# A change to a kernel

A Trainium2 kernel in Tile for eight cores. Each change is traced through the code before it is run; then its result is given, and at the end why.

## The reference

~~~python
import numpy as np
import jax
import jax.numpy as jnp
def _softmax(x, axis=-1):
    return jax.nn.softmax(x, axis=axis)
def _gelu(x):
    return jax.nn.gelu(x, approximate=True)
def _silu(x):
    return jax.nn.silu(x)
def _sigmoid(x):
    return jax.nn.sigmoid(x)
def _layernorm(x, axis=-1, eps=1e-05):
    m = jnp.mean(x, axis=axis, keepdims=True)
    v = jnp.var(x, axis=axis, keepdims=True)
    return (x - m) / jnp.sqrt(v + eps)
def _scatter_add(tgt, idx, src, axis=0):
    return tgt.at[idx].add(src)
def _segment_sum(src, seg, n):
    return jax.ops.segment_sum(src, seg, n)
kernel_name = 'mk_seq_preln_d1_jaxref_r8_7f64cf'
def setup_float32(seed: int=0):
    np.random.seed(seed)
    _w = jnp.asarray
    def _L0_attn_setup():
        import jax, jax.numpy as jnp
        import numpy as np
        B, S, D, H = (2, 256, 256, 16)
        HD = D // H
        def _alibi_slopes(num_heads):
            ratio = 2.0 ** (-8.0 / num_heads)
            return ratio ** jnp.arange(1, num_heads + 1, dtype=jnp.float32)
        key = jax.random.key(0)
        ks = jax.random.split(key, 9)
        sd = 1.0 / np.sqrt(D)
        inp = {'x': jax.random.normal(ks[0], (B, S, D), dtype=jnp.float32)}
        for i, name in enumerate(['Wq', 'Wk', 'Wv', 'Wo']):
            inp[name] = jax.random.normal(ks[1 + i], (D, D), dtype=jnp.float32) * sd
        for i, name in enumerate(['bq', 'bk', 'bv', 'bo']):
            inp[name] = jax.random.normal(ks[5 + i], (D,), dtype=jnp.float32) * 0.02
        return inp
    _L0_attn_in = _L0_attn_setup()
    def _L0_ffn_setup():
        import jax, jax.numpy as jnp
        import numpy as np
        EPS = 1e-08
        def _quantize(w):
            gamma = jnp.mean(jnp.abs(w))
            return jnp.clip(jnp.round(w / (gamma + EPS)), -1.0, 1.0)
        def _bitlinear(x, w):
            return jnp.matmul(x, _quantize(w).T)
        key = jax.random.key(0)
        k1, k2, k3, k4 = jax.random.split(key, 4)
        d, h = (256, 704)
        x = jax.random.normal(k1, (4, 256, d), dtype=jnp.float32)
        w1 = jax.random.normal(k2, (h, d), dtype=jnp.float32)
        w2 = jax.random.normal(k3, (h, d), dtype=jnp.float32)
        w3 = jax.random.normal(k4, (d, h), dtype=jnp.float32)
        return {'x': x, 'w1': w1, 'w2': w2, 'w3': w3}
    _L0_ffn_in = _L0_ffn_setup()
    _d = {'L0_attn_x': _L0_attn_in['x'], 'L0_attn_Wq': _L0_attn_in['Wq'], 'L0_attn_bq': _L0_attn_in['bq'], 'L0_attn_Wk': _L0_attn_in['Wk'], 'L0_attn_bk': _L0_attn_in['bk'], 'L0_attn_Wv': _L0_attn_in['Wv'], 'L0_attn_bv': _L0_attn_in['bv'], 'L0_attn_Wo': _L0_attn_in['Wo'], 'L0_attn_bo': _L0_attn_in['bo'], 'L0_ffn_w1': _L0_ffn_in['w1'], 'L0_ffn_w2': _L0_ffn_in['w2'], 'L0_ffn_w3': _L0_ffn_in['w3']}
    _x0 = _d['L0_attn_x']
    _d['L0_attn_x'] = jax.random.normal(jax.random.fold_in(jax.random.key(0), 1), (1, 2048, 256), dtype=_x0.dtype)
    del _x0
    return _d
def reference_float32(L0_attn_x, L0_attn_Wq, L0_attn_bq, L0_attn_Wk, L0_attn_bk, L0_attn_Wv, L0_attn_bv, L0_attn_Wo, L0_attn_bo, L0_ffn_w1, L0_ffn_w2, L0_ffn_w3):
    def _L0_attn_ref(x, Wq, bq, Wk, bk, Wv, bv, Wo, bo):
        import jax, jax.numpy as jnp
        import numpy as np
        B, S, D, H = (2, 256, 256, 16)
        HD = D // H
        def _alibi_slopes(num_heads):
            ratio = 2.0 ** (-8.0 / num_heads)
            return ratio ** jnp.arange(1, num_heads + 1, dtype=jnp.float32)
        b, s, d = x.shape
        def proj(W, bias):
            return (x @ W + bias).reshape(b, s, H, HD).transpose(0, 2, 1, 3)
        q, k, v = (proj(Wq, bq), proj(Wk, bk), proj(Wv, bv))
        scores = jnp.einsum('bhqd,bhkd->bhqk', q, k) / jnp.sqrt(jnp.float32(HD))
        distances = jnp.arange(1 - s, 1, dtype=jnp.float32)
        bias = _alibi_slopes(H)[None, :, None, None] * distances[None, None, None, :]
        scores = scores + bias
        causal = jnp.tril(jnp.ones((s, s), dtype=bool))[None, None]
        scores = jnp.where(causal, scores, jnp.finfo(scores.dtype).min)
        attn = jax.nn.softmax(scores, axis=-1)
        ctx = jnp.einsum('bhqk,bhkd->bhqd', attn, v)
        ctx = ctx.transpose(0, 2, 1, 3).reshape(b, s, d)
        return ctx @ Wo + bo
    def _L0_ffn_ref(x, w1, w2, w3):
        import jax, jax.numpy as jnp
        import numpy as np
        EPS = 1e-08
        def _quantize(w):
            gamma = jnp.mean(jnp.abs(w))
            return jnp.clip(jnp.round(w / (gamma + EPS)), -1.0, 1.0)
        def _bitlinear(x, w):
            return jnp.matmul(x, _quantize(w).T)
        x1 = _bitlinear(x, w1)
        x2 = _bitlinear(x, w2)
        hidden = jax.nn.sigmoid(x1) * x2
        return _bitlinear(hidden, w3)
    x = L0_attn_x
    x = x + _L0_attn_ref(_layernorm(x, axis=-1), L0_attn_Wq, L0_attn_bq, L0_attn_Wk, L0_attn_bk, L0_attn_Wv, L0_attn_bv, L0_attn_Wo, L0_attn_bo)
    x = x + _L0_ffn_ref(_layernorm(x, axis=-1), L0_ffn_w1, L0_ffn_w2, L0_ffn_w3)
    return x
_drawn_inputs = setup_float32
def setup_float32(seed=0):
    import zlib
    import numpy as np
    out = dict(_drawn_inputs(seed))
    spreads = {}
    factors = {'L0_attn_bq': 6.572, 'L0_attn_bk': 8.0}
    for name, (base, spread) in spreads.items():
        noise = np.random.default_rng([zlib.crc32(name.encode()), seed]).standard_normal(out[name].shape)
        drawn = base * np.exp(spread * noise) if base else spread * noise
        out[name] = jnp.asarray(drawn.astype(out[name].dtype))
    for name, factor in factors.items():
        out[name] = (out[name] * factor).astype(out[name].dtype)
    return out
def setup_inputs():
    return {k: jnp.asarray(v).astype(jnp.bfloat16) for k, v in setup_float32(0).items()}
def reference(**inputs):
    out = reference_float32(**{k: v.astype(jnp.float32) for k, v in inputs.items()})
    return jax.tree.map(lambda v: v.astype(jnp.bfloat16), out)
~~~

## The kernel

This version passes the check below.

~~~python
import contextlib
import numpy as np
import ml_dtypes
import concourse.bass as bass
from concourse import mybir
BF = mybir.dt.bfloat16
F32 = mybir.dt.float32
I32 = mybir.dt.int32
ALU = mybir.AluOpType
ACTF = mybir.ActivationFunctionType
AX = mybir.AxisListType
S, D, H, HD = 2048, 256, 16, 16
NCH, CH = 4, 512
FF = 704
GROUPS = [list(range(8))]
def input_shard_spec():
    return {}
def _split_bf16(v, n):
    out = []
    r = np.asarray(v, np.float64)
    for _ in range(n):
        a = r.astype(ml_dtypes.bfloat16)
        out.append(a)
        r = r - a.astype(np.float64)
    return out
def _tables():
    j = np.arange(S)
    ka = np.zeros((2, 2, 32, S), ml_dtypes.bfloat16)
    qa = np.zeros((8, 2, 2, 32, S), ml_dtypes.bfloat16)
    for e in (16, 17):
        ka[:, :, e] = 128 * (j // 128)
        ka[:, :, e + 2] = j % 128
    ka[:, :, 20:23] = 1.0
    for c in range(8):
        for h in range(2):
            s = np.float32(2.0 ** (-8.0 / H)) ** np.float32(2 * c + h + 1)
            shi, slo = _split_bf16(s, 2)
            su = float(shi) + float(slo)
            qa[c, :, h, 16] = qa[c, :, h, 18] = shi
            qa[c, :, h, 17] = qa[c, :, h, 19] = slo
            for k, part in enumerate(_split_bf16(-su * j, 3)):
                qa[c, :, h, 20 + k] = part
    ident = np.eye(128, dtype=np.float32)
    p = np.arange(128)
    tri = np.where(p[:, None] > p[None, :], -1e30, 0.0)
    cst = np.concatenate([ident, tri], 1).astype(ml_dtypes.bfloat16)
    return ka.reshape(128, S), qa.reshape(8, 128, S), cst
def kernel(tc, ins, outs):
    nc = tc.nc
    x = ins["L0_attn_x"][0]
    out = outs[0][0]
    ka_np, qa_np, cst_np = _tables()
    ka_d = nc.inline_tensor(ka_np, name="t_ka")
    qa_d = nc.inline_tensor(qa_np, name="t_qa")
    cst_d = nc.inline_tensor(cst_np, name="t_cst")
    pid = nc.partition_id()
    def own(ap):
        return ap[bass.ds(pid, 1)].squeeze(0)
    with contextlib.ExitStack() as st:
        con = st.enter_context(tc.tile_pool(name="con", bufs=1))
        wk = st.enter_context(tc.tile_pool(name="wk", bufs=2))
        pP = st.enter_context(tc.tile_pool(name="pP", bufs=5))
        psc = st.enter_context(tc.psum_pool(name="psc", bufs=3))
        pctx = st.enter_context(tc.psum_pool(name="pctx", bufs=1))
        pm = st.enter_context(tc.psum_pool(name="pm", bufs=1))
        def ct(shape, dt, name):
            return con.tile(shape, dt, name=name)
        xg = [ct([128, 2, 512], BF, f"xg{c}") for c in range(2)]
        xg2 = ct([128, 2, 2, 512], BF, "xg2")
        gsum = ct([1, 8, 4], F32, "gsum")
        w12g = ct([128, 8, 2, 2, 88], BF, "w12g")
        w3g = ct([128, 8, 6, 32], BF, "w3g")
        cA = ct([128, 2, 128], BF, "cA")
        cB = [ct([128, 2, 64], BF, f"cB{c}") for c in range(2)]
        oA = ct([128, 8, D], BF, "oA")
        oB = [ct([64, 8, D], BF, f"oB{c}") for c in range(2)]
        shared = [t[:] for t in [xg[1], xg2, gsum, w12g, w3g, cA, oA] + cB + oB]
        st.enter_context(tc.manual_schedule())
        cc = st.enter_context(tc.collective(replica_groups=GROUPS, sems=11, shared_outs=shared))
        sem = dict(zip(("x1", "x2", "ws", "w", "c0", "c1", "c2", "c3", "oA", "oB0", "oB1"), cc.sems))
        nc.scalar.preload_act_table_set("natural_log_exp_and_others")
        xo = [ct([128, D], BF, f"xo{a}") for a in range(2)]
        xown = own(x.rearrange("(c s p) d -> s c p d", s=8, p=64))
        xl = ct([128, 4, D], BF, "xl")
        nc.sync.dma_start(out=xl[:], in_=x[0:CH].rearrange("(t p) d -> p t d", p=128))
        nc.scalar.dma_start(out=xo[0][0:64], in_=xown[1])
        wst = ct([128, 3, 2, 32], BF, "wst")
        wsrc = [own(ins[n].rearrange("(k p) (s e) -> s p k e", p=128, s=8)) for n in ("L0_attn_Wq", "L0_attn_Wk", "L0_attn_Wv")]
        cst = ct([128, 256], BF, "cst")
        ident = cst[:, 0:128]
        tri = cst[:, 128:256]
        bst = ct([1, 2, 32], BF, "bst")
        ka = [ct([128, CH], BF, f"ka{c}") for c in range(NCH)]
        qa = [ct([128, CH], BF, f"qa{c}") for c in range(NCH)]
        qsrc = own(qa_d)
        def load_aug(c):
            nc.sync.dma_start(out=ka[c][:], in_=ka_d[:, c * CH:(c + 1) * CH])
            nc.sync.dma_start(out=qa[c][:], in_=qsrc[:, c * CH:(c + 1) * CH])
        w12s = ct([128, 2, D], BF, "w12s")
        w3s = ct([32, FF], BF, "w3s")
        for c2 in range(2):
            nc.sync.dma_start(out=xo[1][64 * c2:64 * c2 + 64], in_=xown[2 + c2])
        nc.scalar.dma_start(out=cst[:], in_=cst_d[:, :])
        nc.sync.dma_start(out=wst[:, 1], in_=wsrc[1])
        nc.sync.dma_start(out=wst[:, 0], in_=wsrc[0])
        for q, n in enumerate(("L0_attn_bq", "L0_attn_bk")):
            nc.sync.dma_start(out=bst[:, q], in_=own(ins[n].rearrange("(s o e) -> s o e", s=8, o=1)))
        load_aug(0)
        nc.sync.dma_start(out=wst[:, 2], in_=wsrc[2])
        for i, n in enumerate(("L0_ffn_w1", "L0_ffn_w2")):
            nc.sync.dma_start(out=w12s[0:88, i], in_=own(ins[n].rearrange("(s p) d -> s p d", s=8)))
        nc.sync.dma_start(out=w3s[:], in_=own(ins["L0_ffn_w3"].rearrange("(s p) f -> s p f", s=8)))
        load_aug(1)
        load_aug(2)
        nc.sync.dma_start(out=xo[0][64:128], in_=xown[0])
        wo = ct([128, 2, D], BF, "wo")
        for h in range(2):
            nc.sync.dma_start(out=wo[:, h], in_=ins["L0_attn_Wo"].rearrange("(r h e) d -> h r e d", r=8, h=2)[h])
        load_aug(3)
        bvt = ct([128, 2], BF, "bvt")
        for h in range(2):
            nc.sync.dma_start(out=bvt[:, h:h + 1], in_=ins["L0_attn_bv"].rearrange("(r h e o) -> h r e o", r=8, h=2, o=1)[h])
        bo = ct([1, D], BF, "bo")
        nc.sync.dma_start(out=bo[:], in_=ins["L0_attn_bo"].rearrange("(o d) -> o d", o=1))
        xB = ct([64, 2, D], BF, "xB")
        for c2 in range(2):
            nc.sync.dma_start(out=xB[:, c2], in_=xown[2 + c2])
        eps = ct([128, 1], F32, "eps")
        nc.gpsimd.memset(eps[:], 1e-5)
        wqk = ct([128, 2, 2, 2, 2, 32], BF, "wqk")
        nc.gpsimd.memset(wqk[:], 0.0)
        brow = ct([1, 2, 2, 2, 32], BF, "brow")
        nc.gpsimd.memset(brow[:], 0.0)
        vaug = [ct([128, 4, 2, 17], BF, f"vaug{c}") for c in range(NCH)]
        for c in range(NCH):
            nc.gpsimd.memset(vaug[c][:], 1.0)
        ones = ct([128, 128], BF, "ones")
        nc.gpsimd.memset(ones[:], 1.0)
        onesf = ct([128, 128], F32, "onesf")
        nc.gpsimd.memset(onesf[:], 1.0)
        wab = ct([128, 4], F32, "wab")
        nc.gpsimd.memset(wab[:], 0.0)
        QT = [ct([128, CH], BF, f"QT{c}") for c in range(NCH)]
        KT = [ct([128, CH], BF, f"KT{c}") for c in range(NCH)]
        bqk = ct([128, 2], F32, "bqk")
        xnTo = [ct([128, 2, 2, 64], BF, f"xnTo{a}") for a in range(2)]
        xnt = [ct([128, D], BF, f"xn{a}") for a in range(2)]
        stt = ct([128, 6, 6], F32, "stt")
        mv = ct([128, 6, 2], F32, "mv")
        rs = ct([128, 6, 2], F32, "rs")
        xnl = ct([128, 4, D], BF, "xnl")
        nmr = ct([128, 2], F32, "nmr")
        def stats(i, src):
            P = src.shape[0]
            nc.vector.bn_stats(out=stt[0:P, i], in_=src)
            nc.vector.bn_aggr(out=mv[0:P, i], in_=stt[0:P, i])
        def rstd(a, b):
            P = 64 if a == 4 else 128
            nc.scalar.activation(rs[0:P, a:b, 0], mv[0:P, a:b, 1], ACTF.Ln, bias=eps[0:P])
            nc.scalar.activation(rs[0:P, a:b, 1], rs[0:P, a:b, 0], ACTF.Exp, scale=-0.5)
        def apply(eng, i, src, dst):
            P = dst.shape[0]
            eng.tensor_scalar(out=dst, in0=src, scalar1=mv[0:P, i, 0:1], scalar2=rs[0:P, i, 1:2], op0=ALU.subtract, op1=ALU.mult)
        def ln_first():
            for t in range(4):
                stats(t, xl[:, t])
            rstd(0, 4)
            stats(4, xo[0][0:64])
            rstd(4, 5)
            apply(nc.vector, 0, xl[:, 0], xnl[:, 0])
            nc.vector.scalar_tensor_tensor(out=nmr[:], in0=mv[:, 2:4, 0], scalar=-1.0, in1=rs[:, 2:4, 1], op0=ALU.mult, op1=ALU.mult)
            apply(nc.vector, 1, xl[:, 1], xnl[:, 1])
            apply(nc.vector, 4, xo[0][0:64], xnt[0][0:64])
            for t in (2, 3):
                nc.scalar.activation(xnl[:, t], xl[:, t], ACTF.Identity, bias=nmr[:, t - 2:t - 1], scale=rs[:, t, 1:2])
            for q in (1, 0):
                for r in range(2):
                    nc.vector.tensor_scalar(out=wqk[:, q, :, r, :, 0:16], in0=wst[:, q].rearrange("p k (h e) -> p k h e", h=2), scalar1=0.25 if q == 0 else 1.0, scalar2=None, op0=ALU.mult)
                    nc.gpsimd.tensor_copy(out=brow[:, q, r, :, 0:16], in_=bst[:, q].rearrange("p (h e) -> p h e", h=2))
            stats(5, xo[1][:])
            rstd(5, 6)
            nc.scalar.preload_act_table_set("exp_and_others")
            tps = psc.tile([128, 2, 1024], BF, name="tpx", tag="sc")
            for t in range(4):
                for k in range(2):
                    nc.tensor.transpose(tps[:, k, t * 128:(t + 1) * 128], xnl[:, t, k * 128:(k + 1) * 128], ident)
                warm(1)
            for k in range(2):
                nc.vector.tensor_copy(out=xg[0][:, k], in_=tps[:, k, 0:512])
            bias_cols()
            warm(2)
            apply(nc.vector, 5, xo[1][:], xnt[1][:])
        def ln_send(a):
            P = (64, 128)[a]
            tp = pm.tile([128, 2, P], BF, name="tp", tag="m")
            for k in range(2):
                nc.tensor.transpose(tp[:, k], xnt[a][0:P, k * 128:(k + 1) * 128], ident[0:P, 0:P])
            if a == 0:
                nc.vector.tensor_copy(out=xnTo[0][:, 1], in_=tp[:])
                cc.remote_dma_broadcast_einops(xg[1][:], xnTo[0][:, 1], remote_sem=sem["x1"], repeat="R p k f -> S p k (R f)")
                cc.wait_inc(sem["x1"], 16, acquire=[xg[1][:]])
            else:
                nc.vector.tensor_copy(out=xnTo[1][:].rearrange("p c k r -> p k c r"), in_=tp[:].rearrange("p k (c r) -> p k c r", c=2))
                cc.remote_dma_broadcast_einops(xg2[:].rearrange("p c k r -> p (c k) r"), xnTo[1][:].rearrange("p c k r -> p (c k) r"), remote_sem=sem["x2"], repeat="R p k f -> S p k (R f)")
                cc.wait_inc(sem["x2"], 16, acquire=[xg2[:]])
        def xnT(c, k):
            return xg[c][:, k] if c < 2 else xg2[:, c - 2, k]
        def bias_cols():
            pb = pm.tile([128, 2], F32, name="pb", tag="m")
            for q in range(2):
                nc.tensor.matmul(pb[:, q:q + 1], lhsT=brow[:, q].rearrange("p a b c -> p (a b c)"), rhs=ones[0:1, 0:1], start=True, stop=True)
            nc.vector.tensor_scalar(out=bqk[:, 0:1], in0=pb[:, 0:1], scalar1=0.25, scalar2=None, op0=ALU.mult)
            nc.vector.tensor_copy(out=bqk[:, 1:2], in_=pb[:, 1:2])
        def proj_first():
            pk = psc.tile([128, 512], F32, name="pk", tag="sc")
            pq = psc.tile([128, 512], F32, name="pq", tag="sc")
            for t, aug in ((pk, ka[0]), (pq, qa[0])):
                nc.tensor.matmul(t[:], lhsT=ident, rhs=aug[:], start=True, stop=False)
            for k in range(2):
                for t, q in ((pk, 1), (pq, 0)):
                    nc.tensor.matmul(t[:], lhsT=wqk[:, q, k].rearrange("p a b c -> p (a b c)"), rhs=xnT(0, k), start=False, stop=(k == 1))
            for a, b in ((0, 128), (128, 512)):
                nc.scalar.activation(KT[0][:, a:b], pk[:, a:b], ACTF.Identity, bias=bqk[:, 1:2])
            nc.vector.tensor_scalar(out=QT[0][:], in0=pq[:], scalar1=bqk[:, 0:1], scalar2=None, op0=ALU.add)
        def proj(c, q):
            ps = pm.tile([128, 512], F32, name="psm", tag="m")
            for k in range(2):
                nc.tensor.matmul(ps[:], lhsT=wqk[:, q, k].rearrange("p a b c -> p (a b c)"), rhs=xnT(c, k), start=(k == 0), stop=(k == 1))
            dst, aug = (KT[c], ka[c]) if q else (QT[c], qa[c])
            nc.vector.scalar_tensor_tensor(out=dst[:], in0=ps[:], scalar=bqk[:, q:q + 1], in1=aug[:], op0=ALU.add, op1=ALU.add)
        def proj_v(c):
            pv = pm.tile([128, 4, 32], F32, name="pv", tag="m")
            for t in range(4):
                for k in range(2):
                    nc.tensor.matmul(pv[:, t], lhsT=xnT(c, k)[:, 128 * t:128 * t + 128], rhs=wst[:, 2, k], start=(k == 0), stop=(k == 1))
            nc.vector.tensor_copy(out=vaug[c][:, :, :, 0:16], in_=pv[:].rearrange("p t (h e) -> p t h e", h=2))
        wth = ct([128, 8], F32, "wth")
        I16 = mybir.dt.int16
        wa12 = ct([88, 2 * D], BF, "wa12")
        wa3 = ct([32, FF], BF, "wa3")
        def w_sum0():
            for d_, s_ in ((wa12[:], w12s[0:88].rearrange("p i d -> p (i d)")), (wa3[:], w3s[:])):
                nc.vector.tensor_scalar(out=d_.bitcast(I16), in0=s_.bitcast(I16), scalar1=0x7FFF, scalar2=None, op0=ALU.bitwise_and)
        def w_sum1():
            pa = pm.tile([128, 4], F32, name="pa", tag="m")
            for i in range(2):
                for k in range(2):
                    nc.tensor.matmul(pa[:, i:i + 1], lhsT=wa12[:, i * D + 128 * k:i * D + 128 * k + 128], rhs=ones[0:88, 0:1], start=(k == 0), stop=(k == 1), skip_group_check=True)
            for m in range(6):
                n = 128 if m < 5 else 64
                nc.tensor.matmul(pa[0:n, 2:3], lhsT=wa3[:, 128 * m:128 * m + n], rhs=ones[0:32, 0:1], start=(m == 0), stop=(m == 5), skip_group_check=True)
            nc.vector.tensor_copy(out=wab[:, 0:3], in_=pa[:, 0:3])
        def w_sum2():
            ps = pm.tile([1, 4], F32, name="ps1", tag="m")
            nc.tensor.matmul(ps[:], lhsT=onesf[:, 0:1], rhs=wab[:], start=True, stop=True)
            ws = ct([1, 4], F32, "ws")
            nc.vector.tensor_copy(out=ws[:], in_=ps[:])
            cc.remote_dma_broadcast_einops(gsum[:], ws[:], remote_sem=sem["ws"], repeat="R p f -> S p R f")
            cc.wait_inc(sem["ws"], 16, acquire=[gsum[:]])
        gsr = ct([1, 4], F32, "gsr")
        def w_thr0():
            nc.vector.tensor_reduce(out=gsr[:], in_=gsum[:].rearrange("p r f -> p f r"), axis=AX.X, op=ALU.add)
        def w_thr1():
            ps = pm.tile([128, 4], F32, name="ps2", tag="m")
            nc.tensor.matmul(ps[:], lhsT=onesf[0:1, :], rhs=gsr[:], start=True, stop=True)
            nc.vector.tensor_scalar(out=wth[:, 0:3], in0=ps[:, 0:3], scalar1=1.0 / (FF * D), scalar2=1e-8, op0=ALU.mult, op1=ALU.add)
            nc.vector.tensor_scalar(out=wth[:, 3:6], in0=wth[:, 0:3], scalar1=-0.5, scalar2=None, op0=ALU.mult)
            nc.vector.tensor_scalar(out=wth[:, 0:3], in0=wth[:, 0:3], scalar1=0.5, scalar2=None, op0=ALU.mult)
        w12q = ct([88, 2, D], BF, "w12q")
        w3q = ct([32, FF], BF, "w3q")
        w3r = ct([32, FF], BF, "w3r")
        tmp = ct([88, 2, D], BF, "wtmp")
        tmp3 = ct([32, FF], BF, "wtmp3")
        def w_quant(which):
            for i, (s_, t_, d_, P) in enumerate(((w12s[0:88, 0], tmp[:, 0], w12q[:, 0], 88), (w12s[0:88, 1], tmp[:, 1], w12q[:, 1], 88), (w3s[:], tmp3[:], w3r[:], 32))):
                if i not in which:
                    continue
                nc.vector.tensor_scalar(out=t_, in0=s_, scalar1=wth[0:P, 3 + i:4 + i], scalar2=None, op0=ALU.is_lt)
                nc.vector.scalar_tensor_tensor(out=d_, in0=s_, scalar=wth[0:P, i:i + 1], in1=t_, op0=ALU.is_gt, op1=ALU.subtract)
            if 2 in which:
                for a, b, m in ((0, 80, 5), (80, 88, 1)):
                    dv = w3q[:, 8 * a:8 * b].rearrange("p (m r e) -> p r m e", m=m, r=8)
                    nc.gpsimd.tensor_copy(out=dv, in_=w3r[:].rearrange("p (r h) -> p r h", r=8)[:, :, a:b].rearrange("p r (m e) -> p r m e", m=m))
        w12o = ct([128, 2, 2, 88], BF, "w12o")
        w3o = ct([128, 6, 32], BF, "w3o")
        def w_tr():
            tp = pm.tile([128, 2, 2, 88], BF, name="tpw", tag="m")
            for k in range(2):
                for i in range(2):
                    nc.tensor.transpose(tp[:, k, i], w12q[:, i, k * 128:(k + 1) * 128], ident[0:88, 0:88])
            nc.vector.tensor_copy(out=w12o[:], in_=tp[:])
        def w_tr3():
            tp = pm.tile([128, 6, 32], BF, name="tpv", tag="m")
            for m in range(6):
                n = 16 if m < 5 else 8
                nc.tensor.transpose(tp[0:8 * n, m], w3q[:, 128 * m:128 * m + 8 * n], ident[0:32, 0:32])
            nc.vector.tensor_copy(out=w3o[:, 0:5], in_=tp[:, 0:5])
            nc.vector.tensor_copy(out=w3o[0:64, 5], in_=tp[0:64, 5])
            cc.remote_dma_broadcast_einops(w12g[:].rearrange("p s k i h -> p s (k i h)"), w12o[:].rearrange("p k i h -> p (k i h)"), remote_sem=sem["w"], repeat="R p f -> S p R f")
            cc.remote_dma_broadcast_einops(w3g[:].rearrange("p s m d -> p s (m d)"), w3o[:].rearrange("p m d -> p (m d)"), remote_sem=sem["w"], repeat="R p f -> S p R f")
            cc.wait_inc(sem["w"], 32, acquire=[w12g[:], w3g[:]])
        w12T = ct([128, 2, 2, FF], BF, "w12T")
        def w_local():
            for k in range(2):
                for i in range(2):
                    nc.gpsimd.tensor_copy(out=w12T[:, k, i, 0:640].rearrange("p (m r e) -> p r m e", m=5, r=8), in_=w12g[:, :, k, i, 0:80].rearrange("p r (m e) -> p r m e", m=5))
                    nc.gpsimd.tensor_copy(out=w12T[:, k, i, 640:704].rearrange("p (r e) -> p r e", r=8), in_=w12g[:, :, k, i, 80:88])
        nc.gpsimd.memset(w3o[64:128, 5], 0.0)
        xbA = ct([128, D], F32, "xbA")
        xbB = ct([64, 2, D], F32, "xbB")
        def resid():
            bvb = ct([128, 2, 128], BF, "bvb")
            for h in range(2):
                nc.vector.tensor_scalar(out=bvb[:, h], in0=ones[:], scalar1=bvt[:, h:h + 1], scalar2=None, op0=ALU.mult)
            pb = pm.tile([128, D], F32, name="pbb", tag="m")
            nc.tensor.matmul(pb[:], lhsT=bvb[:, 0], rhs=wo[:, 0], start=True, stop=False)
            nc.tensor.matmul(pb[:], lhsT=bvb[:, 1], rhs=wo[:, 1], start=False, stop=False)
            nc.tensor.matmul(pb[:], lhsT=ones[0:1, :], rhs=bo[:], start=False, stop=True)
            nc.vector.tensor_tensor(out=xbA[:], in0=xo[0][:], in1=pb[:], op=ALU.add)
            for c in range(2):
                nc.vector.tensor_tensor(out=xbB[:, c], in0=xB[:, c], in1=pb[0:64], op=ALU.add)
        glist = []
        for c in range(NCH):
            banks = []
            for kb in range(4 * c):
                for h in range(2):
                    banks.append([(h, kb, 0)])
            for h in range(2):
                banks.append([(h, 4 * c, 0)])
            for h in range(2):
                banks.append([(h, 4 * c + 1, 128), (h, 4 * c + 3, 384)])
            for h in range(2):
                banks.append([(h, 4 * c + 2, 256)])
            gs = [banks[i:i + 2] for i in range(0, len(banks), 2)]
            for i, g in enumerate(gs):
                glist.append((c, g, i == 0, i == len(gs) - 1))
        G = len(glist)
        sct, ptt, cxt = {}, {}, {}
        def scores(gis):
            for gi in gis:
                c, g, _, _ = glist[gi]
                sc = sct[gi] = psc.tile([128, 2, 512], F32, name="sc", tag="sc")
                for b, pieces in enumerate(g):
                    off = 0
                    for (h, kb, q0) in pieces:
                        if kb >= 4 * c:
                            nc.tensor.matmul(sc[:, b, off:off + 128], lhsT=ident, rhs=tri, start=off == 0, stop=False, skip_group_check=True)
                        off += 512 - q0
            for gi in gis:
                c, g, _, _ = glist[gi]
                sc = sct[gi]
                for b, pieces in enumerate(g):
                    off = 0
                    for (h, kb, q0) in pieces:
                        n = 512 - q0
                        rg = (kb % 2) * 2 + h
                        pr = slice(32 * rg, 32 * rg + 32)
                        nc.tensor.matmul(sc[:, b, off:off + n], lhsT=KT[kb // 4][pr, (kb % 4) * 128:(kb % 4 + 1) * 128], rhs=QT[c][pr, q0:512], start=kb < 4 * c, stop=True, skip_group_check=True, tile_position=(32 * rg, 0))
                        off += n
        def expo(gi):
            g = glist[gi][1]
            w = sum(512 - q0 for (_, _, q0) in g[0])
            pt = ptt[gi] = pP.tile([128, 2, 512], BF, name="pt")
            nc.scalar.activation(pt[:, :, 0:w], sct[gi][:, :, 0:w], ACTF.Exp)
        def av(gi):
            c, g, first, last = glist[gi]
            if first:
                cxt[c] = pctx.tile([128, 4, 2, 32], F32, name="cx")
            cx = cxt[c]
            for b, pieces in enumerate(g):
                off = 0
                for (h, kb, q0) in pieces:
                    for t in range(q0 // 128, 4):
                        nc.tensor.matmul(cx[:, t, h, 0:17], lhsT=ptt[gi][:, b, off:off + 128], rhs=vaug[kb // 4][:, kb % 4, h], start=first, stop=last, skip_group_check=True)
                        first = False
                        off += 128
            if last:
                normalise(c)
        cT = [ct([32, 512], BF, f"cT{c}") for c in range(NCH)]
        def normalise(c):
            cx = cxt[c]
            rz = wk.tile([128, 4, 2, 1], F32, name="rz")
            cn = wk.tile([128, 4, 2, 16], BF, name="cn")
            if c < NCH - 1:
                cs = wk.tile([128, 4, 2, 17], F32, name="cs")
                nc.vector.tensor_copy(out=cs[:], in_=cx[:, :, :, 0:17])
            else:
                cs = cx
            nc.vector.reciprocal(out=rz[:], in_=cs[:, :, :, 16:17])
            nc.vector.tensor_tensor(out=cn[:], in0=cs[:, :, :, 0:16], in1=rz[:].broadcast_to([128, 4, 2, 16]), op=ALU.mult)
            def rest():
                tp = pm.tile([32, 512], BF, name="tpc", tag="m")
                for t in range(4):
                    nc.tensor.transpose(tp[:, t * 128:(t + 1) * 128], cn[:, t].rearrange("p h e -> p (h e)"), ident)
                nc.vector.tensor_copy(out=cT[c][:], in_=tp[:])
                dst = cA[:, :, 64 * (1 - c):64 * (2 - c)] if c < 2 else cB[c - 2][:]
                for h in range(2):
                    cc.remote_dma_broadcast_einops(dst[:, h], cT[c][16 * h:16 * h + 16], remote_sem=sem[f"c{c}"], rearrange="R p (S f) -> S (R p) f")
                cc.wait_inc(sem[f"c{c}"], 32, acquire=[dst])
            pending.append(rest)
        pending = []
        def ffn_steps(P, cl, xb, oall, osem, stores, tail):
            S_ = {}
            nm = osem
            def s_wo():
                po = pm.tile([P, D], F32, name="po", tag="m")
                for h in range(2):
                    nc.tensor.matmul(po[:], lhsT=cl[:, h], rhs=wo[:, h], start=(h == 0), stop=(h == 1))
                y = S_["y"] = ct([P, D], F32, "y" + nm)
                nc.vector.tensor_tensor(out=y[:], in0=po[:], in1=xb, op=ALU.add)
                stt = ct([P, 6], F32, "st" + nm)
                mv = ct([P, 2], F32, "mv" + nm)
                sm = ct([P, 4], F32, "sm" + nm)
                nc.vector.bn_stats(out=stt[:], in_=y[:])
                nc.vector.bn_aggr(out=mv[:], in_=stt[:])
                r = sm[:, 1:2]
                if tail:
                    nc.scalar.activation(sm[:, 0:1], mv[:, 1:2], ACTF.Ln, bias=eps[0:P])
                    nc.scalar.activation(r, sm[:, 0:1], ACTF.Exp, scale=-0.5)
                    nc.scalar.preload_act_table_set("exp_and_others")
                else:
                    nc.vector.tensor_scalar(out=sm[:, 0:1], in0=mv[:, 1:2], scalar1=1e-5, scalar2=None, op0=ALU.add)
                    ri = r.bitcast(I32)
                    nc.vector.tensor_scalar(out=sm[:, 2:3], in0=sm[:, 0:1], scalar1=-0.5, scalar2=None, op0=ALU.mult)
                    nc.vector.tensor_scalar(out=ri, in0=sm[:, 0:1].bitcast(I32), scalar1=1, scalar2=None, op0=ALU.logical_shift_right)
                    nc.vector.tensor_scalar(out=ri, in0=ri, scalar1=-1.0, scalar2=float(0x5F3759DF), op0=ALU.mult, op1=ALU.add)
                    for _ in range(2):
                        nc.vector.tensor_scalar(out=sm[:, 3:4], in0=r, scalar1=r, scalar2=sm[:, 2:3], op0=ALU.mult, op1=ALU.mult)
                        nc.vector.tensor_scalar(out=r, in0=sm[:, 3:4], scalar1=1.5, scalar2=r, op0=ALU.add, op1=ALU.mult)
                xn2 = S_["xn2"] = ct([P, D], BF, "xn2" + nm)
                nc.vector.tensor_scalar(out=xn2[:], in0=y[:], scalar1=mv[:, 0:1], scalar2=r, op0=ALU.subtract, op1=ALU.mult)
            def s_tr():
                tp = pm.tile([128, 2, P], BF, name="tp2", tag="m")
                for k in range(2):
                    nc.tensor.transpose(tp[:, k], S_["xn2"][:, k * 128:(k + 1) * 128], ident[0:P, 0:P])
                x2T = S_["x2T"] = ct([128, 2, P], BF, "x2T" + nm)
                nc.vector.tensor_copy(out=x2T[:], in_=tp[:])
                S_["th"] = ct([128, 6, P], F32, "th" + nm)
                S_["hd"] = ct([128, 6, P], BF, "hd" + nm)
            def mm1(i, ms):
                f = pm.tile([128, len(ms), P], F32, name="f", tag="m") if not (tail and i == 1) else pctx.tile([128, len(ms), P], F32, name="f2", tag="cx")
                for j, m in enumerate(ms):
                    n = 16 if m < 5 else 8
                    for k in range(2):
                        nc.tensor.matmul(f[0:8 * n, j], lhsT=w12T[:, k, i, 128 * m:128 * m + 8 * n], rhs=S_["x2T"][:, k], start=(k == 0), stop=(k == 1))
                return f
            def parts(ms):
                full = [m for m in ms if m < 5]
                r = [(128, slice(full[0], full[-1] + 1), slice(0, len(full)))]
                if 5 in ms:
                    r.append((64, slice(5, 6), slice(len(full), len(full) + 1)))
                return r
            def s_f1(ms):
                f = mm1(0, ms)
                for (pp, a, b) in parts(ms):
                    nc.scalar.activation(S_["th"][0:pp, a], f[0:pp, b], ACTF.Tanh, scale=0.5)
            def s_f2(ms):
                f = mm1(1, ms)
                for (pp, a, b) in parts(ms):
                    nc.vector.scalar_tensor_tensor(out=S_["hd"][0:pp, a], in0=S_["th"][0:pp, a], scalar=1.0, in1=f[0:pp, b], op0=ALU.add, op1=ALU.mult)
            def s_o():
                p2 = pm.tile([P, D], F32, name="p2", tag="m")
                for m in range(6):
                    pp = 128 if m < 5 else 64
                    nc.tensor.matmul(p2[:], lhsT=S_["hd"][0:pp, m], rhs=w3g[0:pp, :, m], start=(m == 0), stop=(m == 5))
                ob = ct([P, D], BF, "ob" + nm)
                nc.vector.scalar_tensor_tensor(out=ob[:], in0=p2[:], scalar=0.5, in1=S_["y"][:], op0=ALU.mult, op1=ALU.add)
                cc.remote_dma_broadcast_einops(oall[:], ob[:], remote_sem=sem[osem], repeat="R p f -> S p R f")
                cc.wait_inc(sem[osem], 16, acquire=[oall[:]])
                for c, a in stores:
                    nc.sync.dma_start(out=out[c * CH:(c + 1) * CH, :].rearrange("(r p) d -> p r d", r=8), in_=oall[a:a + 64])
            if P == 128:
                mid = [lambda ms=ms, f=f: f(ms) for ms in ((0, 1, 2), (3, 4, 5)) for f in (s_f1, s_f2)]
            else:
                mid = [lambda: s_f1(range(6)), lambda: s_f2(range(6))]
            return [s_wo, s_tr] + mid + [s_o]
        fA = ffn_steps(128, cA, xbA[:], oA, "oA", ((1, 0), (0, 64)), False)
        fB = ffn_steps(64, cB[0], xbB[:, 0], oB[0], "oB0", ((2, 0),), False)
        fC = ffn_steps(64, cB[1], xbB[:, 1], oB[1], "oB1", ((3, 0),), True)
        def flush():
            while pending:
                pending.pop(0)()
        zz = ct([128, 512], BF, "zz")
        nc.vector.memset(zz[:], 0.0)
        def warm(n):
            w = pctx.tile([128, 512], F32, name="warm", tag="cx")
            for i in range(n):
                nc.tensor.matmul(w[:], lhsT=zz[:, 0:128], rhs=zz[:], start=True, stop=True)
        warm(14)
        ln_first()
        P = lambda c, q: (lambda: proj(c, q))
        V = lambda c: (lambda: proj_v(c))
        proj_first()
        ln_send(0)
        proj_v(0)
        w_sum0()
        fill = {
            0: [P(1, 1)],
            1: [P(1, 0)],
            2: [w_sum1],
            3: [V(1)],
            4: [lambda: ln_send(1), w_sum2],
            6: [flush],
            7: [P(2, 1)],
            8: [w_thr0, w_thr1],
            9: [P(2, 0), lambda: w_quant((2,))],
            10: [V(2)],
            11: [lambda: w_quant((0, 1))],
            12: [w_tr],
            13: [flush],
            14: [w_tr3],
            15: [P(3, 1)],
            16: [resid],
            17: [P(3, 0)],
            18: [w_local, V(3)],
            19: [fA[0]],
            22: [fA[1]],
            23: [fA[2]],
            25: [flush, fA[3]],
            26: [fA[4]],
            28: [fA[5]],
            29: [fA[6]],
            30: [fB[0]],
            33: [fB[1]],
            34: [fB[2]],
        }
        for g in range(G):
            if g % 2 == 0:
                scores([i for i in (g, g + 1) if i < G])
            expo(g)
            if g >= 2:
                av(g - 2)
            for f in fill.get(g, ()):
                f()
        nc.scalar.preload_act_table_set("natural_log_exp_and_others")
        for g in range(G - 2, G):
            av(g)
        fB[3]()
        flush()
        fB[4]()
        for f in fC:
            f()
~~~

## The check

Each version is built for the chip and then run in the instruction-level simulator with its race detector on. The run must end, and the outputs must be finite and agree with the reference within bounds. A version can fail by a data race, a semaphore race, a deadlock, NaN or inf, wrong values, a read of memory that it has not written, or a refusal by the build. The simulator fills memory that was never written with NaN and refuses most reads of bytes that still belong to an earlier tile. Tile gives a tile its slot at its first write; tiles of one tag take their slots in the order in which the code first writes them, while other ready work may be reordered; a deadlock over slots is found when the kernel is built.

## Change 1, to the kernel above

~~~diff
--- before.py
+++ after.py
@@ -25,33 +25,27 @@
     return out
 def _tables():
     j = np.arange(S)
-    ka = np.zeros((2, 2, 32, S), ml_dtypes.bfloat16)
-    qa = np.zeros((8, 2, 2, 32, S), ml_dtypes.bfloat16)
+    aug = np.zeros((8, 2, 2, 32, S), ml_dtypes.bfloat16)
     for e in (16, 17):
-        ka[:, :, e] = 128 * (j // 128)
-        ka[:, :, e + 2] = j % 128
-    ka[:, :, 20:23] = 1.0
+        aug[:, 0, :, e] = 128 * (j // 128)
+        aug[:, 0, :, e + 2] = j % 128
+    aug[:, 0, :, 20:23] = 1.0
     for c in range(8):
         for h in range(2):
             s = np.float32(2.0 ** (-8.0 / H)) ** np.float32(2 * c + h + 1)
             shi, slo = _split_bf16(s, 2)
             su = float(shi) + float(slo)
-            qa[c, :, h, 16] = qa[c, :, h, 18] = shi
-            qa[c, :, h, 17] = qa[c, :, h, 19] = slo
+            aug[c, 1, h, 16] = aug[c, 1, h, 18] = shi
+            aug[c, 1, h, 17] = aug[c, 1, h, 19] = slo
             for k, part in enumerate(_split_bf16(-su * j, 3)):
-                qa[c, :, h, 20 + k] = part
-    ident = np.eye(128, dtype=np.float32)
-    p = np.arange(128)
-    tri = np.where(p[:, None] > p[None, :], -1e30, 0.0)
-    cst = np.concatenate([ident, tri], 1).astype(ml_dtypes.bfloat16)
-    return ka.reshape(128, S), qa.reshape(8, 128, S), cst
+                aug[c, 1, h, 20 + k] = part
+    return aug.reshape(8, 128, S), np.eye(128, dtype=np.float32).astype(ml_dtypes.bfloat16)
 def kernel(tc, ins, outs):
     nc = tc.nc
     x = ins["L0_attn_x"][0]
     out = outs[0][0]
-    ka_np, qa_np, cst_np = _tables()
-    ka_d = nc.inline_tensor(ka_np, name="t_ka")
-    qa_d = nc.inline_tensor(qa_np, name="t_qa")
+    aug_np, cst_np = _tables()
+    aug_d = nc.inline_tensor(aug_np, name="t_aug")
     cst_d = nc.inline_tensor(cst_np, name="t_cst")
     pid = nc.partition_id()
     def own(ap):
@@ -86,16 +80,13 @@
         nc.scalar.dma_start(out=xo[0][0:64], in_=xown[1])
         wst = ct([128, 3, 2, 32], BF, "wst")
         wsrc = [own(ins[n].rearrange("(k p) (s e) -> s p k e", p=128, s=8)) for n in ("L0_attn_Wq", "L0_attn_Wk", "L0_attn_Wv")]
-        cst = ct([128, 256], BF, "cst")
-        ident = cst[:, 0:128]
-        tri = cst[:, 128:256]
+        cst = ct([128, 128], BF, "cst")
+        ident = cst[:]
         bst = ct([1, 2, 32], BF, "bst")
-        ka = [ct([128, CH], BF, f"ka{c}") for c in range(NCH)]
-        qa = [ct([128, CH], BF, f"qa{c}") for c in range(NCH)]
-        qsrc = own(qa_d)
+        aug = [ct([128, CH], BF, f"aug{c}") for c in range(NCH)]
+        asrc = own(aug_d)
         def load_aug(c):
-            nc.sync.dma_start(out=ka[c][:], in_=ka_d[:, c * CH:(c + 1) * CH])
-            nc.sync.dma_start(out=qa[c][:], in_=qsrc[:, c * CH:(c + 1) * CH])
+            nc.sync.dma_start(out=aug[c][:], in_=asrc[:, c * CH:(c + 1) * CH])
         w12s = ct([128, 2, D], BF, "w12s")
         w3s = ct([32, FF], BF, "w3s")
         for c2 in range(2):
@@ -127,9 +118,9 @@
             nc.sync.dma_start(out=xB[:, c2], in_=xown[2 + c2])
         eps = ct([128, 1], F32, "eps")
         nc.gpsimd.memset(eps[:], 1e-5)
-        wqk = ct([128, 2, 2, 2, 2, 32], BF, "wqk")
-        nc.gpsimd.memset(wqk[:], 0.0)
-        brow = ct([1, 2, 2, 2, 32], BF, "brow")
+        wkq = ct([128, 2, 2, 2, 32], BF, "wkq")
+        nc.gpsimd.memset(wkq[:], 0.0)
+        brow = ct([1, 2, 2, 32], BF, "brow")
         nc.gpsimd.memset(brow[:], 0.0)
         vaug = [ct([128, 4, 2, 17], BF, f"vaug{c}") for c in range(NCH)]
         for c in range(NCH):
@@ -140,9 +131,10 @@
         nc.gpsimd.memset(onesf[:], 1.0)
         wab = ct([128, 4], F32, "wab")
         nc.gpsimd.memset(wab[:], 0.0)
-        QT = [ct([128, CH], BF, f"QT{c}") for c in range(NCH)]
-        KT = [ct([128, CH], BF, f"KT{c}") for c in range(NCH)]
-        bqk = ct([128, 2], F32, "bqk")
+        KQ = [ct([128, CH], BF, f"KQ{c}") for c in range(NCH)]
+        KR = [ct([128, CH], BF, f"KR{c}") for c in range(NCH)]
+        QR = [ct([128, CH], BF, f"QR{c}") for c in range(NCH)]
+        bcol = ct([128, 1], F32, "bcol")
         xnTo = [ct([128, 2, 2, 64], BF, f"xnTo{a}") for a in range(2)]
         xnt = [ct([128, D], BF, f"xn{a}") for a in range(2)]
         stt = ct([128, 6, 6], F32, "stt")
@@ -173,10 +165,9 @@
             apply(nc.vector, 4, xo[0][0:64], xnt[0][0:64])
             for t in (2, 3):
                 nc.scalar.activation(xnl[:, t], xl[:, t], ACTF.Identity, bias=nmr[:, t - 2:t - 1], scale=rs[:, t, 1:2])
-            for q in (1, 0):
-                for r in range(2):
-                    nc.vector.tensor_scalar(out=wqk[:, q, :, r, :, 0:16], in0=wst[:, q].rearrange("p k (h e) -> p k h e", h=2), scalar1=0.25 if q == 0 else 1.0, scalar2=None, op0=ALU.mult)
-                    nc.gpsimd.tensor_copy(out=brow[:, q, r, :, 0:16], in_=bst[:, q].rearrange("p (h e) -> p h e", h=2))
+            for i, q, f in ((0, 1, 1.0), (1, 0, 0.25)):
+                nc.vector.tensor_scalar(out=wkq[:, :, i, :, 0:16], in0=wst[:, q].rearrange("p k (h e) -> p k h e", h=2), scalar1=f, scalar2=None, op0=ALU.mult)
+                nc.gpsimd.tensor_scalar(out=brow[:, i, :, 0:16], in0=bst[:, q].rearrange("p (h e) -> p h e", h=2), scalar1=f, scalar2=None, op0=ALU.mult)
             stats(5, xo[1][:])
             rstd(5, 6)
             nc.scalar.preload_act_table_set("exp_and_others")
@@ -206,28 +197,30 @@
         def xnT(c, k):
             return xg[c][:, k] if c < 2 else xg2[:, c - 2, k]
         def bias_cols():
-            pb = pm.tile([128, 2], F32, name="pb", tag="m")
-            for q in range(2):
-                nc.tensor.matmul(pb[:, q:q + 1], lhsT=brow[:, q].rearrange("p a b c -> p (a b c)"), rhs=ones[0:1, 0:1], start=True, stop=True)
-            nc.vector.tensor_scalar(out=bqk[:, 0:1], in0=pb[:, 0:1], scalar1=0.25, scalar2=None, op0=ALU.mult)
-            nc.vector.tensor_copy(out=bqk[:, 1:2], in_=pb[:, 1:2])
+            pb = pm.tile([128, 1], F32, name="pb", tag="m")
+            nc.tensor.matmul(pb[:], lhsT=brow[:].rearrange("p a b c -> p (a b c)"), rhs=ones[0:1, 0:1], start=True, stop=True)
+            nc.vector.tensor_copy(out=bcol[:], in_=pb[:])
         def proj_first():
             pk = psc.tile([128, 512], F32, name="pk", tag="sc")
-            pq = psc.tile([128, 512], F32, name="pq", tag="sc")
-            for t, aug in ((pk, ka[0]), (pq, qa[0])):
-                nc.tensor.matmul(t[:], lhsT=ident, rhs=aug[:], start=True, stop=False)
+            nc.tensor.matmul(pk[:], lhsT=ident, rhs=aug[0][:], start=True, stop=False)
             for k in range(2):
-                for t, q in ((pk, 1), (pq, 0)):
-                    nc.tensor.matmul(t[:], lhsT=wqk[:, q, k].rearrange("p a b c -> p (a b c)"), rhs=xnT(0, k), start=False, stop=(k == 1))
+                nc.tensor.matmul(pk[:], lhsT=wkq[:, k].rearrange("p a b c -> p (a b c)"), rhs=xnT(0, k), start=False, stop=(k == 1))
             for a, b in ((0, 128), (128, 512)):
-                nc.scalar.activation(KT[0][:, a:b], pk[:, a:b], ACTF.Identity, bias=bqk[:, 1:2])
-            nc.vector.tensor_scalar(out=QT[0][:], in0=pq[:], scalar1=bqk[:, 0:1], scalar2=None, op0=ALU.add)
-        def proj(c, q):
+                nc.scalar.activation(KQ[0][0:64, a:b], pk[0:64, a:b], ACTF.Identity, bias=bcol[0:64])
+            nc.vector.tensor_scalar(out=QR[0][0:64], in0=pk[64:128], scalar1=bcol[64:128], scalar2=None, op0=ALU.add)
+            nc.sync.dma_start(out=KR[0][64:128], in_=KQ[0][0:64])
+        def proj(c):
             ps = pm.tile([128, 512], F32, name="psm", tag="m")
             for k in range(2):
-                nc.tensor.matmul(ps[:], lhsT=wqk[:, q, k].rearrange("p a b c -> p (a b c)"), rhs=xnT(c, k), start=(k == 0), stop=(k == 1))
-            dst, aug = (KT[c], ka[c]) if q else (QT[c], qa[c])
-            nc.vector.scalar_tensor_tensor(out=dst[:], in0=ps[:], scalar=bqk[:, q:q + 1], in1=aug[:], op0=ALU.add, op1=ALU.add)
+                nc.tensor.matmul(ps[:], lhsT=wkq[:, k].rearrange("p a b c -> p (a b c)"), rhs=xnT(c, k), start=(k == 0), stop=(k == 1))
+            if c == 1:
+                for dst, r in ((QR[1], slice(64, 128)), (KQ[1], slice(0, 64))):
+                    nc.vector.scalar_tensor_tensor(out=dst[0:64], in0=ps[r], scalar=bcol[r], in1=aug[1][r], op0=ALU.add, op1=ALU.add)
+            else:
+                nc.vector.scalar_tensor_tensor(out=KQ[c][:], in0=ps[:], scalar=bcol[:], in1=aug[c][:], op0=ALU.add, op1=ALU.add)
+                for r in (0, 64):
+                    nc.sync.dma_start(out=QR[c][r:r + 64], in_=KQ[c][64:128])
+            nc.sync.dma_start(out=KR[c][64:128], in_=KQ[c][0:64])
         def proj_v(c):
             pv = pm.tile([128, 4, 32], F32, name="pv", tag="m")
             for t in range(4):
@@ -321,16 +314,10 @@
                 nc.vector.tensor_tensor(out=xbB[:, c], in0=xB[:, c], in1=pb[0:64], op=ALU.add)
         glist = []
         for c in range(NCH):
-            banks = []
-            for kb in range(4 * c):
-                for h in range(2):
-                    banks.append([(h, kb, 0)])
-            for h in range(2):
-                banks.append([(h, 4 * c, 0)])
-            for h in range(2):
-                banks.append([(h, 4 * c + 1, 128), (h, 4 * c + 3, 384)])
-            for h in range(2):
-                banks.append([(h, 4 * c + 2, 256)])
+            banks = [[(h, 4 * c, 0)] for h in range(2)]
+            banks += [[(h, 4 * c + 1, 128), (h, 4 * c + 3, 384)] for h in range(2)]
+            banks += [[(h, 4 * c + 2, 256)] for h in range(2)]
+            banks += [[(h, kb, 0)] for kb in range(4 * c) for h in range(2)]
             gs = [banks[i:i + 2] for i in range(0, len(banks), 2)]
             for i, g in enumerate(gs):
                 glist.append((c, g, i == 0, i == len(gs) - 1))
@@ -343,25 +330,25 @@
                 for b, pieces in enumerate(g):
                     off = 0
                     for (h, kb, q0) in pieces:
-                        if kb >= 4 * c:
-                            nc.tensor.matmul(sc[:, b, off:off + 128], lhsT=ident, rhs=tri, start=off == 0, stop=False, skip_group_check=True)
-                        off += 512 - q0
-            for gi in gis:
-                c, g, _, _ = glist[gi]
-                sc = sct[gi]
-                for b, pieces in enumerate(g):
-                    off = 0
-                    for (h, kb, q0) in pieces:
                         n = 512 - q0
-                        rg = (kb % 2) * 2 + h
+                        rep = kb % 2 if c > 1 else 0
+                        kt = (KQ, KR)[rep][kb // 4]
+                        rg = rep * 2 + h
                         pr = slice(32 * rg, 32 * rg + 32)
-                        nc.tensor.matmul(sc[:, b, off:off + n], lhsT=KT[kb // 4][pr, (kb % 4) * 128:(kb % 4 + 1) * 128], rhs=QT[c][pr, q0:512], start=kb < 4 * c, stop=True, skip_group_check=True, tile_position=(32 * rg, 0))
+                        nc.tensor.matmul(sc[:, b, off:off + n], lhsT=kt[pr, (kb % 4) * 128:(kb % 4 + 1) * 128], rhs=QR[c][pr, q0:512], start=off == 0, stop=True, skip_group_check=True, tile_position=(32 * rg, 0))
                         off += n
+        zero = nc.gpsimd.to_reg(0.0)
         def expo(gi):
-            g = glist[gi][1]
+            c, g, _, _ = glist[gi]
             w = sum(512 - q0 for (_, _, q0) in g[0])
             pt = ptt[gi] = pP.tile([128, 2, 512], BF, name="pt")
             nc.scalar.activation(pt[:, :, 0:w], sct[gi][:, :, 0:w], ACTF.Exp)
+            off = 0
+            for (_, kb, q0) in g[0]:
+                if kb >= 4 * c:
+                    v = pt[:, :, off:off + 128]
+                    nc.gpsimd.affine_select(out=v, in_=v, pattern=[[0, 2], [1, 128]], compare_op=ALU.is_ge, fill=zero, base=0, channel_multiplier=-1)
+                off += 512 - q0
         def av(gi):
             c, g, first, last = glist[gi]
             if first:
@@ -488,41 +475,41 @@
                 nc.tensor.matmul(w[:], lhsT=zz[:, 0:128], rhs=zz[:], start=True, stop=True)
         warm(14)
         ln_first()
-        P = lambda c, q: (lambda: proj(c, q))
+        P = lambda c: (lambda: proj(c))
         V = lambda c: (lambda: proj_v(c))
         proj_first()
         ln_send(0)
         proj_v(0)
         w_sum0()
         fill = {
-            0: [P(1, 1)],
-            1: [P(1, 0)],
-            2: [w_sum1],
-            3: [V(1)],
-            4: [lambda: ln_send(1), w_sum2],
+            0: [P(1)],
+            2: [lambda: ln_send(1)],
+            3: [w_sum1],
+            4: [V(1)],
+            5: [w_sum2],
             6: [flush],
-            7: [P(2, 1)],
+            7: [P(2)],
             8: [w_thr0, w_thr1],
-            9: [P(2, 0), lambda: w_quant((2,))],
-            10: [V(2)],
-            11: [lambda: w_quant((0, 1))],
-            12: [w_tr],
-            13: [flush],
-            14: [w_tr3],
-            15: [P(3, 1)],
-            16: [resid],
-            17: [P(3, 0)],
-            18: [w_local, V(3)],
-            19: [fA[0]],
-            22: [fA[1]],
-            23: [fA[2]],
-            25: [flush, fA[3]],
-            26: [fA[4]],
-            28: [fA[5]],
-            29: [fA[6]],
-            30: [fB[0]],
-            33: [fB[1]],
-            34: [fB[2]],
+            9: [V(2), lambda: w_quant((2,))],
+            10: [lambda: w_quant((0, 1))],
+            11: [w_tr],
+            12: [flush],
+            13: [w_tr3],
+            14: [resid],
+            15: [P(3)],
+            16: [V(3)],
+            17: [fA[0], w_local],
+            20: [fA[1]],
+            21: [fA[2]],
+            23: [fA[3]],
+            24: [flush],
+            25: [fA[4]],
+            27: [fA[5]],
+            28: [fA[6]],
+            29: [fB[0]],
+            32: [fB[1]],
+            33: [fB[2]],
+            35: [fB[3]],
         }
         for g in range(G):
             if g % 2 == 0:
@@ -535,7 +522,6 @@
         nc.scalar.preload_act_table_set("natural_log_exp_and_others")
         for g in range(G - 2, G):
             av(g)
-        fB[3]()
         flush()
         fB[4]()
         for f in fC:
~~~

### Trace

1. The diff in order.
- `_tables`: `ka`, `qa` and `tri` go; one `aug` of shape (8,128,2048) has K rows 0-63 and Q rows 64-127. `cst` is now the identity only.
- Loads: one `aug[c]` [128,512] per chunk from `own(aug_d)`.
- `wkq` [128,2,2,2,32], `brow` [1,2,2,32], `bcol` [128,1]; `KQ`, `KR`, `QR` replace `KT`, `QT`.
- `ln_first`: two weight writes on VectorE, two bias writes on GpSimd.
- `bias_cols`, `proj_first`, `proj`: one 128-row product holds K and Q; sync DMAs replicate rows.
- `glist`: diagonal banks come first. `scores`: the mask matmul goes.
- `expo`: GpSimd `affine_select` masks after the exponential.
- `fill`: new positions; `fB[3]` moves into the loop.

2. Tables. `aug[c,0,h,e]` puts key terms in rows 32h+e and `aug[c,1,h,e]` puts query terms in rows 64+32h+e. The values 128*(j//128) reach 1920 and j%128 reaches 127, both exact in bf16. The product of the augmented rows is su*(key - query), as before. `own(aug_d)` selects the core's [128,2048] table, so `aug[c]` is fully written.

3. Weights and bias. `for i, q, f in ((0, 1, 1.0), (1, 0, 0.25))` fills i=0 with Wk and i=1 with Wq scaled by a power of two. Flattening `wkq[:, k]` gives columns 64i+32h+e, matching `aug`. The `brow` order is the same, and 0.25 in bf16 is exact. The zeros come from the memsets above. No byte is unwritten.

4. `proj_first`: the identity product starts bank `pk`, then k=0 and k=1 accumulate. ScalarE writes `KQ[0][0:64]` in two pieces. VectorE reads `pk[64:128]`, with scalar `bcol[64:128]`, and writes `QR[0][0:64]`. Is a shift from partition 64 to 0 with two different starts a hazard? The hang in the Trainium skill's VectorE page needs two SBUF tensor inputs in different quadrants; here one tensor is in PSUM and the other operand is a pointer scalar. The two engines' PSUM reads also touch different quadrants, 0-1 and 2-3. Closed.

5. Unwritten halves. `QR[0][64:128]`, `QR[1][64:128]`, `KQ[0][64:128]`, `KQ[1][64:128]` and `KR[c][0:64]` have no writer. Are they read? `rep = kb % 2 if c > 1 else 0` keeps c=0 and c=1 at rows 0-63 of `KQ` and `QR`. For c=2, kb=1, h=1: rep=1, rg=3, rows 96-127 of `KR[0]` and `QR[2]`; `KR[0][64:128]` comes by DMA in `proj_first`, and `QR[2]` comes by two DMAs, rows 0-63 and 64-127. For c=3, kb=15: `KR[3][64:128]` comes from the DMA in `proj(3)`. The DMA sources `KQ[c][0:64]` and `KQ[c][64:128]` (c>1) are written first and never rewritten. Every row read has a writer.

6. Score banks. `sc` is two banks of 512 fp32. In the packed bank the first piece, kb=4c+1, has off=0 and 384 columns with `start=off == 0`; the second, kb=4c+3, has off=384 and 128 columns without start. The first clears the bank's written bits, so the second overwrites clear columns. Both kb are odd, hence the same row group, so two row tiles do not meet in one bank within a group. The `sc` tag still needs 6 banks, plus `pctx` 1 and `pm` 1, making 8.

7. Context accumulation. With `banks` reordered, the first piece is (0,4c,0): its first matmul, t=0, starts the `cx` bank and the rest find clear bits and add up properly. For c>=1 the last group is an off-diagonal pair, and only then does `normalise` read. The order is consistent.

8. Schedule. Group counts are 3, 7, 11, 15: ranges 0-2, 3-9, 10-20, 21-35, G=36.
- Chunk 1: scores at g=2, after `P(1)` at 0; `av(3)` at g=5, after `V(1)` at 4.
- Chunk 2: `ln_send(1)` at 2, `P(2)` at 7, scores at 10; `V(2)` at 9, `av(10)` at 12.
- Chunk 3: `P(3)` at 15, scores of group 21 at g=20; `V(3)` at 16.
- Flushes: chunk 0 ends at `av(2)`, g=4, flushed at 6; chunk 1 at `av(9)`, g=11, flushed at 12; chunk 2 at `av(20)`, g=22, flushed at 24; the last one after the loop.
- `fA[0]` at 17 follows both sends into `cA` and `resid` at 14. `w_local` at 17 follows `w_tr3` at 13 and precedes `fA[2]` at 21. `fB[0]` at 29 follows 24; `fB[3]` at 35 precedes `fB[4]`.
All cores have the same order, so no wait stands ahead of the send it needs. Semaphore counts are unchanged.

9. Mask position. `pattern=[[0, 2], [1, 128]]`, `channel_multiplier=-1`, `is_ge` keep column f when f - p >= 0, query not before key. `g[0]` has the same widths as `g[1]`. For the packed group off is 0 then 384, both diagonal blocks. GpSimd works on `pt` in SBUF. The indices are right, and `av` comes after it in the code.

10. What does the exponential see now? Before, `tri` added -1e30 to masked entries in PSUM, so they became 0. Now `nc.scalar.activation(pt[:, :, 0:w], sct[gi][:, :, 0:w], ACTF.Exp)` runs on raw values. On core 0, h=0, the slope is 2^-0.5 = 0.7071. In a diagonal block a masked key can lie 127 after its query, giving a bias of 0.7071*127 = 89.80; at 126 it is 89.10 and at 125 it is 88.39. The fp32 exponential exceeds its largest finite value above about 88.72. The content term q.k/4 over 16 dimensions of roughly unit values spreads by about 1 and has either sign.

11. Are such entries sure to occur? At distance 127 the content must exceed about -1.08, which most draws do; at 126, about -0.38; at 125, about 0.33. Each diagonal block has one, two and three such pairs, and sixteen blocks pass through core 0, so several overflow. The first chance is group 0. The result is +inf, and bf16 has no larger range, so `pt` holds inf until `affine_select` replaces it.

12. Does the inf reach an output? All overflowing pairs have key after query, and the selection overwrites exactly those with 0 before `av`. If the selection is a true select, the outputs stay finite. If the instruction multiplied by a mask, inf times 0 would be NaN. The Trainium skill does not say. The ScalarE instruction itself writes a non-finite intermediate in either case, and the failure class includes inf on the way.

13. Forecast. Layout, replication, banks and schedule all close. The one fault is the unmasked exponential in head 0 on core 0, in the first groups, on every schedule. If intermediates are checked for finiteness it fails there; if only outputs are, the selection removes it and the kernel passes. The likelier result is a stop at an inf on the way, with passing as the alternative.

Verdict before the run: it produces NaN or inf (chance of passing: 36 in 100).

### Result

The version produced NaN or inf.

~~~text
concourse.bass_interp.WorkerFailure: Worker process crashed during simulation: 1 (exit code 1)
Worker 1 raised bass_rust.NonfiniteError: dt.float32@sc_337_set:[[1024, 128], [1, 1024]]_acted has 3 nonfinite elements, 0.002288818359375%
~~~

## Trying a fix

Steps 10 and 11 found it: the ACTF.Exp reading `sc_337` overflows on core 0's masked keys; 3 of 128*1024 elements is the printed percentage. Worker 1 likely numbers a process. The repair can lower exponents by an amount softmax cancels; a constant bias keeps masking afterwards.

~~~diff
--- before.py
+++ after.py
@@ -119,4 +119,6 @@
         eps = ct([128, 1], F32, "eps")
         nc.gpsimd.memset(eps[:], 1e-5)
+        esh = ct([128, 1], F32, "esh")
+        nc.gpsimd.memset(esh[:], -32.0)
         wkq = ct([128, 2, 2, 2, 32], BF, "wkq")
         nc.gpsimd.memset(wkq[:], 0.0)
@@ -343,5 +345,5 @@
             w = sum(512 - q0 for (_, _, q0) in g[0])
             pt = ptt[gi] = pP.tile([128, 2, 512], BF, name="pt")
-            nc.scalar.activation(pt[:, :, 0:w], sct[gi][:, :, 0:w], ACTF.Exp)
+            nc.scalar.activation(pt[:, :, 0:w], sct[gi][:, :, 0:w], ACTF.Exp, bias=esh[:])
             off = 0
             for (_, kb, q0) in g[0]:
~~~

The largest masked bias, 89.80, falls to 57.80, so content below 30 stays finite. The diagonal key keeps every denominator near e^-32, far above fp32 underflow, and the ones column of `vaug` carries the same factor, so the ratio is unchanged. One small tile is added. The remaining risk is a fault hidden behind the first exponential: `affine_select` in place, the replication DMAs or a late ordering error. Chance of passing: 85 in 100.

The patched version passed the check.

The run confirms that with `bias=esh[:]` the activations stay finite and the outputs agree; the patched version was not run on a chip. For the check the patch cures the fault and keeps the whole change, at the price of one small tile and a bias operand. It removes the overflow itself, but by the code the chip's result is not shown to need it. Putting the `tri` product back would also have kept the exponential finite, but would have taken back that part of the change. Finite values cannot show how `affine_select` treats an inf. The constant could instead be taken from the `-su * j` rows in `_tables`; no run tested that.

## Why change 1 failed

The deciding rule comes from the message: a nonfinite value fails at the activation that produces it, whatever a later instruction does. Before the change the `tri` matmul put -1e30 on masked entries in PSUM, so the exponential gave 0 there and no masked score could overflow. The unmasked scores have a bias of at most 0 and never needed that protection.

On a chip. Only the checker objects to this; by the code and the pages no harm to the result on a chip follows (not run).

The trace in hindsight. The forecast was right, and steps 10 and 11 decided it; their thresholds -1.08, -0.38 and 0.33 recount correctly. The result settles the doubt of steps 12 and 13: the activation's own result is checked for finiteness, before the selection can remove it. The chance of 36 rested on the guess that perhaps only outputs are checked. The patched version passed with the layout, replication, score banks and schedule of steps 4 to 8 unchanged, so for this check they hold. That `affine_select` would also have removed an inf remains a reading of `fill=zero`, not run.

To carry over. When a causal mask moves from before an exponential to after it, compute the largest masked score, including the positional bias at its steepest slope, against the fp32 exp limit near 88.72; this check tests the activation's result itself.
